# A change to a kernel

A Trainium2 kernel in raw Bass. Each change is traced through the code before it is run; then its result is given, and at the end why.

## The reference

~~~python
import numpy as np
import jax
import jax.numpy as jnp
def _softmax(x, axis=-1):
    return jax.nn.softmax(x, axis=axis)
def _gelu(x):
    return jax.nn.gelu(x, approximate=True)
def _silu(x):
    return jax.nn.silu(x)
def _sigmoid(x):
    return jax.nn.sigmoid(x)
def _layernorm(x, axis=-1, eps=1e-05):
    m = jnp.mean(x, axis=axis, keepdims=True)
    v = jnp.var(x, axis=axis, keepdims=True)
    return (x - m) / jnp.sqrt(v + eps)
def _scatter_add(tgt, idx, src, axis=0):
    return tgt.at[idx].add(src)
def _segment_sum(src, seg, n):
    return jax.ops.segment_sum(src, seg, n)
kernel_name = 'mk_adj_preln_d1_adj_r2_474416'
def setup_inputs(seed: int=0):
    np.random.seed(seed)
    _w = jnp.asarray
    def _rec_inputs():
        import jax
        import jax.numpy as jnp
        _gk = jax.random.key(seed)
        x = -9.806e-05 + 1 * jax.random.normal(jax.random.fold_in(_gk, 1), (4096, 64), jnp.float32)
        _a = jax.random.bernoulli(jax.random.fold_in(_gk, 2), 0.00390625, (4096, 4096))
        _af = _a.astype(jnp.float32)
        adj = _af
        return (x, adj)
    x, adj = _rec_inputs()
    def _L0_gnn_setup():
        import jax, jax.numpy as jnp
        import numpy as np
        N, D_IN, D_OUT = (4096, 64, 64)
        MAX_NEIGH = 100
        DECAY = 0.5
        key = jax.random.key(seed)
        k1, k2, k3, k4 = jax.random.split(key, 4)
        stdv = 1.0 / np.sqrt(D_OUT)
        inputs = {'input': jax.random.normal(k1, (N, D_IN), dtype=jnp.float32), 'adj': jax.random.randint(k2, (N, N), 0, 2).astype(jnp.float32), 'weight': jax.random.uniform(k3, (D_IN, D_OUT), minval=-stdv, maxval=stdv, dtype=jnp.float32), 'bias': jax.random.uniform(k4, (D_OUT,), minval=-stdv, maxval=stdv, dtype=jnp.float32)}
        return inputs
    _L0_gnn_all = _L0_gnn_setup()
    _L0_gnn_in = {k: v for k, v in _L0_gnn_all.items() if k in ('weight', 'bias')}
    del _L0_gnn_all
    return {'x': x, 'adj': adj, 'L0_gnn_weight': _L0_gnn_in['weight'], 'L0_gnn_bias': _L0_gnn_in['bias']}
def reference(x, adj, L0_gnn_weight, L0_gnn_bias):
    import jax
    import jax.numpy as jnp
    def _L0_gnn_ref(input, adj, weight, bias):
        import jax, jax.numpy as jnp
        import numpy as np
        N, D_IN, D_OUT = (4096, 64, 64)
        MAX_NEIGH = 100
        DECAY = 0.5
        support = input @ weight
        mask = (adj != 0).astype(support.dtype)
        rank = jnp.cumsum(mask, axis=1)
        deg = rank[:, -1:]
        k = jnp.minimum(deg, float(MAX_NEIGH))
        pos = rank - (deg - k)
        w = mask * jnp.where(pos > 0, DECAY ** (k - pos), 0.0)
        out = w @ support + bias
        return out
    h = jnp.maximum(_layernorm(x, axis=-1), 0.0)
    x = x + _L0_gnn_ref(h, adj, L0_gnn_weight, L0_gnn_bias)
    return x
_drawn_inputs = setup_inputs
def setup_inputs(seed=0):
    import zlib
    import numpy as np
    out = dict(_drawn_inputs(seed))
    spreads = {}
    factors = {}
    for name, (base, spread) in spreads.items():
        noise = np.random.default_rng([zlib.crc32(name.encode()), seed]).standard_normal(out[name].shape)
        drawn = base * np.exp(spread * noise) if base else spread * noise
        out[name] = jnp.asarray(drawn.astype(out[name].dtype))
    for name, factor in factors.items():
        out[name] = (out[name] * factor).astype(out[name].dtype)
    return out
~~~

## The kernel

This version passes the check below. Lines that stand in the diff are not repeated here, as marked.

~~~python
import concourse.bass as bass
from concourse import mybir
from contextlib import ExitStack
# ... lines 4 to 10 stand in the diff
    N, D = x.shape
# ... lines 12 to 37 stand in the diff
            return ctx.enter_context(nc.sbuf_tensor(name, shape, dt))
        def pb(name, shape, dt):
# ... lines 40 to 441 stand in the diff
    import concourse.bacc as bacc
    from concourse import mybir as mb
    from concourse.bass_utils import run_bass_kernel_spmd
    nc = bacc.Bacc("TRN2", target_bir_lowering=False, num_devices=1)
    arrays, args = {}, []
    for name in _INS:
        a = np.ascontiguousarray(inputs[name])
        arrays[f"in_{name}"] = a
        args.append(nc.dram_tensor(f"in_{name}", a.shape, mb.dt.from_np(a.dtype), kind="ExternalInput").ap())
    shape = inputs["x"].shape
    args.append(nc.dram_tensor("out_0", shape, mb.dt.float32, kind="ExternalOutput").ap())
    gnn_decay_kernel(nc, *args)
    r = run_bass_kernel_spmd(nc, [arrays], core_ids=[0])
    return r.results[0]["out_0"]
~~~

## The check

Each version is built for the chip and then run in the instruction-level simulator with its race detector on. The run must end, and the outputs must be finite and agree with the reference within bounds. A version can fail by a data race, a semaphore race, a deadlock, NaN or inf, wrong values, a read of memory that it has not written, or a refusal by the build. The simulator fills memory that was never written with NaN and refuses most reads of bytes that still belong to an earlier tile.

## Change 1, to the kernel above

~~~diff
--- before.py
+++ after.py
@@ -4,7 +4,10 @@
 def gnn_decay_kernel(nc, x, adj, weight, bias, out):
     fp32 = mybir.dt.float32
     bf16 = mybir.dt.bfloat16
+    fp8 = mybir.dt.float8e5
     i16 = mybir.dt.int16
+    u16 = mybir.dt.uint16
+    u8 = mybir.dt.uint8
     ALU = mybir.AluOpType
     ACT = mybir.ActivationFunctionType
     AX = mybir.AxisListType
@@ -12,26 +15,25 @@
     P = 128
     T = N // P
     NT = N // P
-    GT = 4
-    LOADS = 8
-    NG = NT // GT
-    CHAINS = GT
-    LAG = T // 2
-    AHEAD = 2
+    K = 2
+    H = 2
+    BEATS = T // H
+    NU = NT // K
+    LAG = BEATS // 2
+    LOADS = 6
+    RING = 4
+    ACCS = 3
+    CHAINS = 2
     MAX_NEIGH = 100
     STEP = 128.0
     OWN = 128 * STEP
-    FUSED = 11
-    FUSED_LAST = 16
+    MARK = 4
+    MARK_AS_FP8 = 2.0 ** -14
     SCALE = 2.0 ** (127 - MAX_NEIGH)
     EPS = 1e-5
-    SUMS = 2
-    LEVELS = (T // SUMS).bit_length() - 1
-    RND = 4
-    RT = T // RND
-    ROUNDS = range(RND - 1, -1, -1)
+    Q = T // 4
     adj_t = adj.rearrange("(q n) j -> n q j", n=NT)
-    out_p = out.rearrange("(q m k) d -> m q k d", m=NT // 2, k=2)
+    out_p = out.rearrange("(q m k) d -> m q k d", m=NU, k=K)
     ctx = ExitStack()
     with ctx:
         def sb(name, shape, dt):
@@ -40,402 +42,402 @@
             return ctx.enter_context(nc.psum_tensor(name, shape, dt))
         def sem(name):
             return ctx.enter_context(nc.semaphore(name))
-        adj_f = sb("adj_f", [P, LOADS, N], bf16)
-        masks = sb("masks", [P, 2, GT, N], bf16)
-        part_sums = [sb(f"part_sums{l}", [P, 2 * P, T >> (l + 1)], bf16) for l in range(LEVELS - 1)]
-        sums = sb("sums", [P, 2, GT, P, SUMS], bf16)
-        totals_t = sb("totals_t", [P, 2, GT, P], bf16)
-        scaled = sb("scaled", [P, 2 * P, FUSED_LAST], bf16)
-        w_t = sb("w_t", [P, CHAINS, 2, P], bf16)
+        adj_f = sb("adj_f", [P, LOADS, N], fp32)
+        masks = sb("masks", [P, RING, K, N], u8)
+        part1 = sb("part1", [P, K * P * H, 4], u16)
+        part2 = sb("part2", [P, K * P * H, 2], u16)
+        part3 = sb("part3", [P, K * P * H], u16)
+        sums = sb("sums", [P, RING, K, P, H], bf16)
+        totals_t = sb("totals_t", [P, 2, K, P], bf16)
+        w_t = sb("w_t", [P, CHAINS, 2, K * H * P], bf16)
         support = sb("support", [P, T, 3, D], bf16)
         bias_b = sb("bias_b", [P, D], fp32)
-        sum_a = sb("sum_a", [P, 2, D], fp32)
-        sum_b = sb("sum_b", [P, 2, D], fp32)
+        sum_a = sb("sum_a", [P, K, D], fp32)
+        sum_b = sb("sum_b", [P, K, D], fp32)
         x_sb = sb("x_sb", [P, T, D], fp32)
-        xb = x_sb
         cen = sb("cen", [P, T, D], fp32)
-        h = cen
         h_t = sb("h_t", [P, T // 2, P], fp32)
+        sq = sb("sq", [P, T, D], fp32)
+        scaled = sq
         rest = sb("rest", [P, T, D], fp32)
-        sq = rest
-        row_sum = sb("row_sum", [P, T], fp32)
-        mean = sb("mean", [P, T], fp32)
-        sq_sum = sb("sq_sum", [P, T], fp32)
-        var_eps = sb("var_eps", [P, T], fp32)
-        std, rough, newton_a, newton_b = (sb(n, [P, T], fp32) for n in ("std", "rough", "newton_a", "newton_b"))
-        rstd = sb("rstd", [P, T], fp32)
+        row_sum, mean, sq_sum, var_eps, std, rough, newton_a, newton_b, newton_c, rstd = (
+            sb(n, [P, T], fp32) for n in ("row_sum", "mean", "sq_sum", "var_eps", "std", "rough", "newton_a",
+                                          "newton_b", "newton_c", "rstd"))
+        warm = sb("warm", [P, 1], fp32)
         w2 = sb("w2", [P, P], fp32)
         ident_f = sb("ident_f", [P, P], fp32)
         ident = sb("ident", [P, P], bf16)
+        diag_own = sb("diag_own", [P, P], bf16)
         diag_past = sb("diag_past", [P, P], bf16)
+        diag_sum = sb("diag_sum", [P, P], bf16)
         behind = sb("behind", [P, P], bf16)
-        ones = sb("ones", [P, P], bf16)
-        offset = sb("offset", [P, P], bf16)
         chain = [pb(f"chain{c}", [P, 512], fp32) for c in range(CHAINS)]
-        acc = pb("acc", [P, 2, 2, 512], fp32)
-        def support_ps(n):
-            return (chain[2], chain[3], acc[:, 1, 0, :], acc[:, 1, 1, :])[n]
-        x_loaded = sem("x_loaded")
+        acc = [pb(f"acc{a}", [P, 512], fp32) for a in range(ACCS)]
+        tot = pb("tot", [P, 512], fp32)
+        turned = [pb(f"turned{b}", [P, 512], fp32) for b in range(2)]
+        x_loaded = [sem(f"x_loaded{f}") for f in range(2)]
         bias_loaded = sem("bias_loaded")
         weight_loaded = sem("weight_loaded")
         adj_loaded = [sem(f"adj_loaded{k}") for k in range(LOADS)]
         zeroed = sem("zeroed")
         w2_zeroed = sem("w2_zeroed")
         consts_ready = sem("consts_ready")
-        ln_step = sem("ln_step")
-        sum_ready = sem("sum_ready")
-        mean_ready = sem("mean_ready")
-        cen_ready = sem("cen_ready")
-        sq_ready = sem("sq_ready")
-        std_ready = sem("std_ready")
-        h_ready = sem("h_ready")
+        sum_ready = [sem(f"sum_ready{f}") for f in range(2)]
+        mean_ready = [sem(f"mean_ready{f}") for f in range(2)]
+        cen_ready = [sem(f"cen_ready{f}") for f in range(2)]
+        sq_ready = [sem(f"sq_ready{f}") for f in range(2)]
+        sq_sum_ready = [sem(f"sq_sum_ready{f}") for f in range(2)]
+        ln_step = [sem(f"ln_step{f}") for f in range(2)]
+        std_ready = [sem(f"std_ready{f}") for f in range(2)]
         h_turned = sem("h_turned")
         h_t_ready = sem("h_t_ready")
         support_ps_ready = sem("support_ps_ready")
+        scaled_ready = sem("scaled_ready")
         high_ready = sem("high_ready")
         rest_ready = sem("rest_ready")
+        middle_ready = sem("middle_ready")
         low_ready = sem("low_ready")
-        middle_ready = sem("middle_ready")
+        xb_ready = sem("xb_ready")
         mask_ready = sem("mask_ready")
         halved = sem("halved")
-        scaled_ready = sem("scaled_ready")
-        fused = sem("fused")
         sums_ready = sem("sums_ready")
         totals_turned = sem("totals_turned")
         totals_t_ready = sem("totals_t_ready")
         chain_ready = [sem(f"chain_ready{c}") for c in range(CHAINS)]
         w_ready = [sem(f"w_ready{c}") for c in range(CHAINS)]
-        pair_ready = sem("pair_ready")
+        acc_ready = sem("acc_ready")
         low_added = sem("low_added")
         middle_added = sem("middle_added")
-        xb_ready = sem("xb_ready")
         rows_done = sem("rows_done")
         stored = sem("stored")
+        def part_of(tensor, f):
+            return tensor[:, :, :].rearrange("p (h e t) d -> p e h t d", h=2, e=2)[:, 1 - f]
+        def per_row(tensor, f):
+            return tensor[:, :].rearrange("p (h e t) -> p e h t", h=2, e=2)[:, 1 - f]
+        def spread(tensor, f):
+            return per_row(tensor, f).unsqueeze(3).to_broadcast([P, 2, Q, D])
+        def beats_until(u):
+            return BEATS * (u // CHAINS)
         block = ctx.enter_context(nc.Block())
         @block.sync
         def _(sp):
-            sp.dma_start(x_sb[:, :, :], x.rearrange("(p t) d -> p t d", t=T)).then_inc(x_loaded, 16)
-            with sp.Fori(0, 2 * NG) as q:
-                sp.wait_ge(rows_done, q + 1)
-                sp.dma_start(out_p[q], xb[:, bass.ds(2 * q, 2), :]).then_inc(stored, 16)
-            sp.wait_ge(stored, 16 * 2 * NG)
+            xv = x.rearrange("(p h e t) d -> p e h t d", h=2, e=2, t=Q)
+            for f in range(2):
+                sp.dma_start(part_of(x_sb, f), xv[:, 1 - f]).then_inc(x_loaded[f], 16)
+            for n in range(NT):
+                if n >= LOADS:
+                    sp.wait_ge(mask_ready, n - LOADS + 1)
+                sp.dma_start(adj_f[:, n % LOADS, :], adj_t[n]).then_inc(adj_loaded[n % LOADS], 16)
+            for u in range(NU):
+                sp.wait_ge(rows_done, u + 1)
+                sp.dma_start(out_p[u], x_sb[:, K * u:K * u + K, :]).then_inc(stored, 16)
+            sp.wait_ge(stored, 16 * NU)
         @block.gpsimd
         def _(pool):
+            nc.gpsimd.memset(warm[:, :], 1.0).then_inc(w2_zeroed, 1)
             nc.gpsimd.memset(w2[:, :], 0.0).then_inc(w2_zeroed, 1)
-            for k in range(LOADS):
-                pool.dma_start(adj_f[:, k, :], adj_t[k]).then_inc(adj_loaded[k], 16)
-            nc.gpsimd.memset(ident_f[:, :], 0.0).then_inc(zeroed, 1)
-            nc.gpsimd.memset(ident[:, :], 0.0).then_inc(zeroed, 1)
-            nc.gpsimd.memset(diag_past[:, :], 0.0).then_inc(zeroed, 1)
-            nc.gpsimd.memset(behind[:, :], -STEP / OWN).then_inc(zeroed, 1)
-            nc.gpsimd.memset(ones[:, :], 1.0).then_inc(consts_ready, 1)
-            nc.gpsimd.memset(offset[:, :], -(OWN - MAX_NEIGH * STEP) / P).then_inc(consts_ready, 1)
-            pool.wait_ge(zeroed, 4)
-            for m, value in ((ident_f, 1.0), (ident, 1.0), (diag_past, -(OWN + STEP) / OWN)):
+            for m in (ident_f, ident, diag_own, diag_past, diag_sum):
+                nc.gpsimd.memset(m[:, :], 0.0).then_inc(zeroed, 1)
+            nc.gpsimd.memset(behind[:, :], -STEP / MARK).then_inc(zeroed, 1)
+            pool.wait_ge(zeroed, 6)
+            for m, value in ((ident_f, 1.0), (ident, 1.0), (diag_own, OWN / MARK_AS_FP8),
+                             (diag_past, -(OWN + STEP) / MARK_AS_FP8), (diag_sum, -STEP / MARK)):
                 nc.gpsimd.affine_select(out=m[:, :], in_=m[:, :], compare_op=ALU.not_equal, fill=value, base=0,
                                         pattern=[[-1, P]], channel_multiplier=1).then_inc(consts_ready, 1)
             nc.gpsimd.affine_select(out=behind[:, :], in_=behind[:, :], compare_op=ALU.is_gt, fill=0.0, base=0,
                                     pattern=[[-1, P]], channel_multiplier=1).then_inc(consts_ready, 1)
-            pool.wait_ge(mean_ready, 1)
-            nc.gpsimd.tensor_tensor(cen[:, :, :], x_sb[:, :, :], mean[:, :].unsqueeze(2).to_broadcast([P, T, D]),
-                                    ALU.subtract).then_inc(cen_ready, 1)
-            pool.wait_ge(ln_step, 7)
-            pool.wait_ge(cen_ready, 1)
-            for r in ROUNDS:
-                ts = slice(r * RT, (r + 1) * RT)
-                nc.gpsimd.tensor_tensor(h[:, ts, :], cen[:, ts, :],
-                                        rstd[:, ts].unsqueeze(2).to_broadcast([P, RT, D]),
-                                        ALU.mult).then_inc(h_ready, 1)
-            for n, r in enumerate(ROUNDS):
-                ts = slice(r * RT, (r + 1) * RT)
-                if n:
-                    pool.wait_ge(rest_ready, n + 1)
-                    nc.gpsimd.tensor_copy(support[:, ts, 1, :], rest[:, ts, :]).then_inc(middle_ready, 1)
-                pool.wait_ge(middle_ready, n + 1)
-                nc.gpsimd.tensor_tensor(support[:, ts, 2, :], rest[:, ts, :], support[:, ts, 1, :],
-                                        ALU.subtract).then_inc(low_ready, 1)
+            pool.wait_ge(mean_ready[1], 1)
+            nc.gpsimd.tensor_tensor(part_of(cen, 1), part_of(x_sb, 1), spread(mean, 1),
+                                    ALU.subtract).then_inc(cen_ready[1], 1)
             pool.wait_ge(bias_loaded, 16)
-            nc.gpsimd.tensor_tensor(xb[:, :, :], x_sb[:, :, :],
+            pool.wait_ge(cen_ready[0], 1)
+            pool.wait_ge(cen_ready[1], 1)
+            nc.gpsimd.tensor_tensor(x_sb[:, :, :], x_sb[:, :, :],
                                     bias_b[:, :].unsqueeze(1).to_broadcast([P, NT, D]),
                                     ALU.add).then_inc(xb_ready, 1)
-            with pool.Fori(1, NT // LOADS) as r:
-                for k in range(LOADS):
-                    pool.wait_ge(mask_ready, LOADS * r + (k + 1 - LOADS))
-                    pool.dma_start(adj_f[:, k, :], adj_t[LOADS * r + k]).then_inc(adj_loaded[k], 16)
         @block.scalar
         def _(act):
-            act.wait_ge(w2_zeroed, 1)
+            act.wait_ge(w2_zeroed, 2)
             act.dma_start(w2[0:D, 0:D], weight).then_inc(weight_loaded, 16)
             act.dma_start(w2[D:2 * D, D:2 * D], weight).then_inc(weight_loaded, 16)
             act.dma_start(bias_b[:, :], bias.rearrange("(a d) -> a d", a=1).to_broadcast([P, D]))\
                .then_inc(bias_loaded, 16)
-            act.wait_ge(cen_ready, 1)
-            nc.scalar.activation(sq[:, :, :], cen[:, :, :], ACT.Square).then_inc(sq_ready, 1)
-            act.wait_ge(ln_step, 2)
-            nc.scalar.activation(std[:, :], var_eps[:, :], ACT.Sqrt).then_inc(std_ready, 1)
-            def turn_h(n):
-                r = ROUNDS[n]
-                act.wait_ge(h_turned, n + 1)
-                nc.scalar.activation(h_t[:, 4 * r:4 * r + 4, :],
-                                     acc[:, 1, n % 2, :].rearrange("p (a b) -> p a b", a=4),
+            nc.scalar.activation(warm[:, :], warm[:, :], ACT.Sqrt)
+            def square(f):
+                act.wait_ge(cen_ready[f], 1)
+                nc.scalar.activation(part_of(sq, f), part_of(cen, f), ACT.Square).then_inc(sq_ready[f], 1)
+            def root(f):
+                act.wait_ge(ln_step[f], 1)
+                nc.scalar.activation(per_row(std, f), per_row(var_eps, f), ACT.Sqrt).then_inc(std_ready[f], 1)
+            def turn_h(f, b):
+                act.wait_ge(h_turned, 2 * f + b + 1)
+                at = 8 * b + 4 * (1 - f)
+                nc.scalar.activation(h_t[:, at:at + 4, :], turned[b][:, :].rearrange("p (a b) -> p a b", a=4),
                                      ACT.Relu).then_inc(h_t_ready, 1)
-            def high_part(n):
-                r = ROUNDS[n]
-                act.wait_ge(support_ps_ready, n + 1)
-                nc.scalar.activation(support[:, r * RT:(r + 1) * RT, 0, :],
-                                     support_ps(n).rearrange("p (t d) -> p t d", d=D),
-                                     ACT.Copy, scale=SCALE).then_inc(high_ready, 1)
-            def middle_part(n):
-                ts = slice(ROUNDS[n] * RT, (ROUNDS[n] + 1) * RT)
-                act.wait_ge(rest_ready, n + 1)
-                nc.scalar.activation(support[:, ts, 1, :], rest[:, ts, :], ACT.Copy).then_inc(middle_ready, 1)
-            def turn_out(v, i):
-                b, p = i // 2 % 2, i % 2
-                act.wait_ge(totals_turned, 4 * v + (i + 1))
-                nc.scalar.activation(totals_t[:, b, 2 * p:2 * p + 2, :],
-                                     acc[:, b, p, 0:2 * P].rearrange("p (k i) -> p k i", k=2),
+            def high_part(f):
+                act.wait_ge(scaled_ready, 2 * f + 2)
+                nc.scalar.activation(part_of(support[:, :, 0, :], f), part_of(scaled, f),
+                                     ACT.Copy).then_inc(high_ready, 1)
+            def middle_part(f):
+                act.wait_ge(rest_ready, f + 1)
+                nc.scalar.activation(part_of(support[:, :, 1, :], f), part_of(rest, f),
+                                     ACT.Copy).then_inc(middle_ready, 1)
+            def turn_out(u):
+                act.wait_ge(totals_turned, u + 1)
+                b = u % 2
+                nc.scalar.activation(totals_t[:, b, :, :],
+                                     tot[:, b * K * P:(b + 1) * K * P].rearrange("p (k i) -> p k i", k=K),
                                      ACT.Copy).then_inc(totals_t_ready, 1)
-            def weigh(c, n, slot):
-                act.wait_ge(chain_ready[c], n + 1)
-                nc.scalar.activation(w_t[:, c, slot, :].bitcast(i16), chain[c][:, :P],
-                                     ACT.Relu).then_inc(w_ready[c], 1)
-            def phase(v, i, first, last):
-                for n in range(LAG):
-                    if n == LAG - AHEAD + 1 and i + 1 < 2 * NG:
-                        turn_out(v, i + 1)
-                    for c in range(CHAINS):
-                        m = LAG * (i - c // 2) + n
-                        if not (first and c >= 2) and not (last and c < 2):
-                            weigh(c, 4 * LAG * v + m, m % 2)
-            for n in range(RND):
-                turn_h(n)
-                if n:
-                    high_part(n - 1)
+            def weigh(u, s):
+                c = u % CHAINS
+                act.wait_ge(chain_ready[c], beats_until(u) + s + 1)
+                nc.scalar.activation(w_t[:, c, s % 2, :].bitcast(i16), chain[c][:, :], ACT.Relu,
+                                     bias=MAX_NEIGH * STEP - OWN).then_inc(w_ready[c], 1)
+            square(0)
+            turn_h(0, 1)
+            turn_h(0, 0)
+            root(0)
+            high_part(0)
             middle_part(0)
-            turn_out(0, 0)
-            high_part(RND - 1)
-            phase(0, 0, True, False)
-            for i in (1, 2, 3):
-                phase(0, i, False, False)
-            with act.Fori(0, NG // 2 - 2) as v:
-                for i in (4, 5, 6, 7):
-                    phase(v, i, False, False)
-            for i in range(2 * NG - 4, 2 * NG + 1):
-                phase(0, i, False, i == 2 * NG)
+            turn_out(0)
+            square(1)
+            for g in range(LAG * NU + LAG):
+                if g == 1:
+                    turn_h(1, 1)
+                if g == 2:
+                    turn_h(1, 0)
+                    root(1)
+                if g == 3:
+                    high_part(1)
+                if g == 4:
+                    middle_part(1)
+                if g % LAG == LAG - 1 and g // LAG + 1 < NU:
+                    turn_out(g // LAG + 1)
+                for u in (g // LAG - 1, g // LAG):
+                    if 0 <= u < NU:
+                        weigh(u, g - LAG * u)
         @block.vector
         def _(dve):
-            dve.wait_ge(x_loaded, 16)
-            nc.vector.reduce_sum(row_sum[:, :], x_sb[:, :, :], AX.X).then_inc(sum_ready, 1)
-            dve.wait_ge(sum_ready, 1)
-            nc.vector.tensor_scalar(mean[:, :], row_sum[:, :], 1.0 / D, None, ALU.mult).then_inc(mean_ready, 1)
-            def mask(v, i, h2):
-                b, k, g = i // 2 % 2, i % 2 * 2 + h2, i // 2
-                slot, turn = (2 * i + h2) % LOADS, (2 * i + h2) // LOADS
-                dve.wait_ge(adj_loaded[slot], 16 * v + 16 * (turn + 1))
-                if g >= 2:
-                    dve.wait_ge(chain_ready[k], 2 * T * v + T * (g - 1))
-                nc.vector.tensor_scalar(masks[:, b, k, :], adj_f[:, slot, :], 0.0, OWN,
+            def mask(n):
+                u, k = n // K, n % K
+                dve.wait_ge(adj_loaded[n % LOADS], 16 * (n // LOADS + 1))
+                if u >= RING and k == 0:
+                    dve.wait_ge(chain_ready[u % CHAINS], beats_until(u - RING) + BEATS)
+                nc.vector.tensor_scalar(masks[:, u % RING, k, :], adj_f[:, n % LOADS, :], 0.0, float(MARK),
                                         ALU.not_equal, ALU.mult).then_inc(mask_ready, 1)
-            def tiles(i):
-                b, p = i // 2 % 2, i % 2
-                return masks[:, b, 2 * p:2 * p + 2, :].rearrange("q k (p t) -> q (k p) t", t=T)
-            def halve(v, i, l):
-                b, p = i // 2 % 2, i % 2
-                half = T >> (l + 1)
-                if l:
-                    dve.wait_ge(halved, 4 * (LEVELS - 1) * v + ((LEVELS - 1) * i + l))
-                    src = part_sums[l - 1]
-                else:
-                    dve.wait_ge(mask_ready, 8 * v + 2 * (i + 1))
-                    src = tiles(i)
-                if half == SUMS and i >= 4:
-                    dve.wait_ge(rows_done, 4 * v + (i - 3))
-                if half > SUMS:
-                    nc.vector.tensor_tensor(part_sums[l][:, :, :], src[:, :, 0:half], src[:, :, half:2 * half],
+            def halve(u, l):
+                halves = masks[:, u % RING, :, :].rearrange("q k n -> q (k n)").bitcast(u16)\
+                    .rearrange("q (c t) -> q c t", t=Q)
+                if l == 0:
+                    dve.wait_ge(mask_ready, K * (u + 1))
+                    nc.vector.tensor_tensor(part1[:, :, :], halves[:, :, 0:4], halves[:, :, 4:8],
                                             ALU.add).then_inc(halved, 1)
-                else:
-                    nc.vector.tensor_tensor(sums[:, b, 2 * p:2 * p + 2, :, :].rearrange("q k p s -> q (k p) s"),
-                                            src[:, :, 0:half], src[:, :, half:2 * half],
-                                            ALU.add).then_inc(sums_ready, 1)
-            def scale(v, i, steps):
-                if not (isinstance(v, int) and v == 0 and i == 0):
-                    dve.wait_ge(fused, 4 * v + i)
-                nc.vector.tensor_scalar(scaled[:, :, 0:steps], tiles(i)[:, :, 1:steps + 1], -(OWN + STEP) / OWN, None,
-                                        ALU.mult).then_inc(scaled_ready, 1)
-            def fuse(v, i, steps):
-                m = tiles(i)
-                dve.wait_ge(scaled_ready, 4 * v + (i + 1))
-                nc.vector.tensor_tensor(m[:, :, 0:steps], m[:, :, 0:steps], scaled[:, :, 0:steps],
-                                        ALU.add).then_inc(fused, 1)
-            def combine(v, i, part):
-                b, p = i // 2 % 2, i % 2
-                ps = acc[:, b, p, 0:6 * D].rearrange("q (k s d) -> q k s d", k=2, s=3)
-                rows = xb[:, bass.ds(8 * v + 2 * i, 2), :]
+                if l == 1:
+                    dve.wait_ge(halved, 3 * u + 1)
+                    nc.vector.tensor_tensor(part2[:, :, :], part1[:, :, 0:2], part1[:, :, 2:4],
+                                            ALU.add).then_inc(halved, 1)
+                if l == 2:
+                    dve.wait_ge(halved, 3 * u + 2)
+                    nc.vector.tensor_tensor(part3[:, :], part2[:, :, 0], part2[:, :, 1],
+                                            ALU.add).then_inc(halved, 1)
+                if l == 3:
+                    dve.wait_ge(halved, 3 * u + 3)
+                    if u >= RING:
+                        dve.wait_ge(chain_ready[u % CHAINS], beats_until(u - RING) + 1)
+                    both = part3[:, :].bitcast(u8).rearrange("q (c e) -> q c e", e=2)
+                    nc.vector.tensor_tensor(sums[:, u % RING, :, :, :].rearrange("q k p h -> q (k p h)"),
+                                            both[:, :, 0], both[:, :, 1], ALU.add).then_inc(sums_ready, 1)
+            def combine(u, part):
+                ps = acc[u % ACCS][:, 0:K * 3 * D].rearrange("q (k s d) -> q k s d", k=K, s=3)
+                rows = x_sb[:, K * u:K * u + K, :]
                 if part == 0:
-                    dve.wait_ge(pair_ready, 4 * v + (i + 1))
+                    dve.wait_ge(acc_ready, u + 1)
                     nc.vector.tensor_tensor(sum_a[:, :, :], ps[:, :, 2, :], rows, ALU.add).then_inc(low_added, 1)
                 if part == 1:
-                    dve.wait_ge(low_added, 4 * v + (i + 1))
+                    dve.wait_ge(low_added, u + 1)
                     nc.vector.tensor_tensor(sum_b[:, :, :], ps[:, :, 1, :], sum_a[:, :, :],
                                             ALU.add).then_inc(middle_added, 1)
                 if part == 2:
-                    dve.wait_ge(middle_added, 4 * v + (i + 1))
+                    dve.wait_ge(middle_added, u + 1)
                     nc.vector.tensor_tensor(rows, ps[:, :, 0, :], sum_b[:, :, :], ALU.add).then_inc(rows_done, 1)
-            def rest_part(n):
-                ts = slice(ROUNDS[n] * RT, (ROUNDS[n] + 1) * RT)
-                dve.wait_ge(high_ready, n + 1)
-                nc.vector.scalar_tensor_tensor(
-                    out=rest[:, ts, :], in0=support_ps(n).rearrange("p (t d) -> p t d", d=D), scalar=SCALE,
-                    in1=support[:, ts, 0, :], op0=ALU.mult, op1=ALU.subtract).then_inc(rest_ready, 1)
-            def rstd_rows():
-                dve.wait_ge(sq_ready, 1)
-                nc.vector.reduce_sum(sq_sum[:, :], sq[:, :, :], AX.X).then_inc(ln_step, 1)
-                dve.wait_ge(ln_step, 1)
-                nc.vector.tensor_scalar(var_eps[:, :], sq_sum[:, :], 1.0 / D, EPS, ALU.mult, ALU.add)\
-                    .then_inc(ln_step, 1)
-                dve.wait_ge(std_ready, 1)
-                nc.vector.reciprocal(rough[:, :], std[:, :]).then_inc(ln_step, 1)
-                dve.wait_ge(ln_step, 3)
-                nc.vector.tensor_tensor(newton_a[:, :], rough[:, :], rough[:, :], ALU.mult).then_inc(ln_step, 1)
-                dve.wait_ge(ln_step, 4)
-                nc.vector.tensor_tensor(newton_b[:, :], newton_a[:, :], var_eps[:, :], ALU.mult).then_inc(ln_step, 1)
-                dve.wait_ge(ln_step, 5)
-                nc.vector.tensor_scalar(newton_a[:, :], newton_b[:, :], -0.5, 1.5, ALU.mult, ALU.add)\
-                    .then_inc(ln_step, 1)
-                dve.wait_ge(ln_step, 6)
-                nc.vector.tensor_tensor(rstd[:, :], newton_a[:, :], rough[:, :], ALU.mult).then_inc(ln_step, 1)
-            mask(0, 0, 0)
-            rstd_rows()
-            mask(0, 0, 1)
-            for l in range(LEVELS):
-                halve(0, 0, l)
+            def means(f):
+                dve.wait_ge(x_loaded[f], 16)
+                nc.vector.reduce_sum(per_row(row_sum, f), part_of(x_sb, f), AX.X).then_inc(sum_ready[f], 1)
+                dve.wait_ge(sum_ready[f], 1)
+                nc.vector.tensor_scalar(per_row(mean, f), per_row(row_sum, f), 1.0 / D, None,
+                                        ALU.mult).then_inc(mean_ready[f], 1)
+            def variance(f):
+                dve.wait_ge(sq_ready[f], 1)
+                nc.vector.reduce_sum(per_row(sq_sum, f), part_of(sq, f), AX.X).then_inc(sq_sum_ready[f], 1)
+                dve.wait_ge(sq_sum_ready[f], 1)
+                nc.vector.tensor_scalar(per_row(var_eps, f), per_row(sq_sum, f), 1.0 / D, EPS, ALU.mult,
+                                        ALU.add).then_inc(ln_step[f], 1)
+            def deviation(f):
+                dve.wait_ge(std_ready[f], 1)
+                nc.vector.reciprocal(per_row(rough, f), per_row(std, f)).then_inc(ln_step[f], 1)
+                dve.wait_ge(ln_step[f], 2)
+                nc.vector.tensor_tensor(per_row(newton_a, f), per_row(rough, f), per_row(rough, f),
+                                        ALU.mult).then_inc(ln_step[f], 1)
+                dve.wait_ge(ln_step[f], 3)
+                nc.vector.tensor_tensor(per_row(newton_b, f), per_row(newton_a, f), per_row(var_eps, f),
+                                        ALU.mult).then_inc(ln_step[f], 1)
+                dve.wait_ge(ln_step[f], 4)
+                nc.vector.tensor_scalar(per_row(newton_c, f), per_row(newton_b, f), -0.5 * SCALE, 1.5 * SCALE,
+                                        ALU.mult, ALU.add).then_inc(ln_step[f], 1)
+                dve.wait_ge(ln_step[f], 5)
+                nc.vector.tensor_tensor(per_row(rstd, f), per_row(newton_c, f), per_row(rough, f),
+                                        ALU.mult).then_inc(ln_step[f], 1)
+            def scale(f):
+                dve.wait_ge(ln_step[f], 6)
+                for b in range(2):
+                    dve.wait_ge(support_ps_ready, 2 * f + 2 - b)
+                    ts = slice(T // 2 * b + Q * (1 - f), T // 2 * b + Q * (2 - f))
+                    nc.vector.tensor_tensor(scaled[:, ts, :], acc[1 + b][:, :].rearrange("p (t d) -> p t d", d=D),
+                                            rstd[:, ts].unsqueeze(2).to_broadcast([P, Q, D]),
+                                            ALU.mult).then_inc(scaled_ready, 1)
+            def rest_part(f):
+                dve.wait_ge(high_ready, f + 1)
+                nc.vector.tensor_tensor(part_of(rest, f), part_of(scaled, f), part_of(support[:, :, 0, :], f),
+                                        ALU.subtract).then_inc(rest_ready, 1)
+            def low_part(f):
+                dve.wait_ge(middle_ready, f + 1)
+                nc.vector.tensor_tensor(part_of(support[:, :, 2, :], f), part_of(rest, f),
+                                        part_of(support[:, :, 1, :], f), ALU.subtract).then_inc(low_ready, 1)
+            means(0)
+            nc.vector.tensor_tensor(part_of(cen, 0), part_of(x_sb, 0), spread(mean, 0),
+                                    ALU.subtract).then_inc(cen_ready[0], 1)
+            means(1)
+            mask(0)
+            variance(0)
+            deviation(0)
+            scale(0)
+            rest_part(0)
+            mask(1)
+            low_part(0)
+            for l in range(4):
+                halve(0, l)
+            mask(2)
+            variance(1)
+            deviation(1)
+            mask(3)
+            scale(1)
+            for l in range(4):
+                halve(1, l)
+                if l == 0:
+                    rest_part(1)
                 if l == 2:
-                    rest_part(0)
-            rest_part(1)
-            def pair(v, i):
-                mask(v, i, 0)
-                if i == 1:
-                    rest_part(2)
-                mask(v, i, 1)
-                for l in range(LEVELS):
-                    halve(v, i, l)
-                    if i == 1 and l == 0:
-                        rest_part(3)
-                    if i >= 4 and l < 3:
-                        combine(v, i - 4, l)
-                    if l == 1:
-                        scale(v, i - 1, FUSED)
-                    if l == 2:
-                        fuse(v, i - 1, FUSED)
-            for i in (1, 2, 3):
-                pair(0, i)
+                    low_part(1)
             dve.wait_ge(xb_ready, 1)
-            with dve.Fori(0, NG // 2 - 1) as v:
-                for i in (4, 5, 6, 7):
-                    pair(v, i)
-            scale(NG // 2 - 1, 3, FUSED_LAST)
-            fuse(NG // 2 - 1, 3, FUSED_LAST)
-            for i in range(4):
+            for u in range(2, NU + 2):
+                for k in range(K):
+                    if u < NU:
+                        mask(K * u + k)
+                for l in range(4):
+                    if u < NU:
+                        halve(u, l)
+                    if u >= 4 and l < 3:
+                        combine(u - 4, l)
+            for u in (NU - 2, NU - 1):
                 for part in range(3):
-                    combine(NG // 2 - 1, i, part)
+                    combine(u, part)
         @block.tensor
         def _(pe):
-            pe.wait_ge(consts_ready, 6)
-            def turn_h(n):
-                pe.wait_ge(h_ready, n + 1)
-                if n >= 2:
-                    pe.wait_ge(h_t_ready, n - 1)
+            def turn_h(f, b):
+                pe.wait_ge(cen_ready[f], 1)
+                if f:
+                    pe.wait_ge(h_t_ready, 2 - b)
                 for q in range(4):
-                    t = ROUNDS[n] * RT + 2 * q
-                    last = nc.tensor.transpose(acc[:, 1, n % 2, q * P:(q + 1) * P],
-                                               h[:, t:t + 2, :].rearrange("p t d -> p (t d)"), ident_f[:, :])
+                    t = T // 2 * b + Q * (1 - f) + 2 * q
+                    last = nc.tensor.transpose(turned[b][:, q * P:(q + 1) * P],
+                                               cen[:, t:t + 2, :].rearrange("p t d -> p (t d)"), ident_f[:, :])
                 last.then_inc(h_turned, 1)
-            def make_support(n):
-                pe.wait_ge(h_t_ready, n + 1)
+            def make_support(f, b):
+                pe.wait_ge(h_t_ready, 2 * f + 2 - b)
+                if f:
+                    pe.wait_ge(scaled_ready, 2)
                 for q in range(4):
-                    last = nc.tensor.matmul(support_ps(n)[:, q * P:(q + 1) * P], h_t[:, 4 * ROUNDS[n] + q, :],
+                    last = nc.tensor.matmul(acc[1 + b][:, q * P:(q + 1) * P], h_t[:, 8 * b + 4 * (1 - f) + q, :],
                                             w2[:, :], start=True, stop=True)
                 last.then_inc(support_ps_ready, 1)
+            def turn_totals(u):
+                pe.wait_ge(sums_ready, u + 1)
+                for k in range(K):
+                    at = (u % 2 * K + k) * P
+                    for h in range(H):
+                        last = nc.tensor.matmul(tot[:, at:at + P], sums[:, u % RING, k, :, h], ident[:, :],
+                                                start=(k == 0 and h == 0), stop=(h == H - 1), skip_group_check=True)
+                last.then_inc(totals_turned, 1)
+            def column(u, k, t):
+                return masks[:, u % RING, k, :].bitcast(fp8).rearrange("q (p t) -> q p t", t=T)[:, :, t]
+            def base(u):
+                c, b = u % CHAINS, u % 2
+                pe.wait_ge(totals_t_ready, u + 1)
+                if u >= CHAINS:
+                    pe.wait_ge(w_ready[c], beats_until(u))
+                of = chain[c][:, :].rearrange("p (k h i) -> p h k i", k=K, h=H)
+                for h in range(H):
+                    nc.tensor.matmul(of[:, h], behind[:, :], totals_t[:, b, :, :],
+                                     start=(h == 0), stop=False, skip_group_check=True)
+                for k in range(K):
+                    nc.tensor.matmul(of[:, 1, k], sums[:, u % RING, k, :, 1], diag_sum[:, :],
+                                     start=False, stop=False, skip_group_check=True)
+            def count(u, s):
+                c = u % CHAINS
+                if s == 0:
+                    base(u)
+                else:
+                    pe.wait_ge(w_ready[c], beats_until(u) + s)
+                for k in range(K):
+                    for h in range(H):
+                        t = T - 1 - BEATS * h - s
+                        at = (k * H + h) * P
+                        if s:
+                            nc.tensor.matmul(chain[c][:, at:at + P], column(u, k, t + 1), diag_past[:, :],
+                                             start=False, stop=False, skip_group_check=True)
+                        last = nc.tensor.matmul(chain[c][:, at:at + P], column(u, k, t), diag_own[:, :],
+                                                start=False, stop=True, skip_group_check=True)
+                last.then_inc(chain_ready[c], 1)
+            def product(u, s):
+                c, a = u % CHAINS, u % ACCS
+                if u == 0 and s % Q == 0:
+                    pe.wait_ge(low_ready, s // Q + 1)
+                if s == 0 and u >= ACCS:
+                    pe.wait_ge(rows_done, u - ACCS + 1)
+                if s == BEATS - 1:
+                    pe.wait_ge(w_ready[c], beats_until(u) + BEATS)
+                for k in range(K):
+                    for h in range(H):
+                        t = T - 1 - BEATS * h - s
+                        at = (k * H + h) * P
+                        last = nc.tensor.matmul(acc[a][:, k * 3 * D:(k + 1) * 3 * D], w_t[:, c, s % 2, at:at + P],
+                                                support[:, t, :, :].rearrange("p s d -> p (s d)"),
+                                                start=(s == 0 and k == 0 and h == 0),
+                                                stop=(s == BEATS - 1 and h == H - 1), skip_group_check=True)
+                if s == BEATS - 1:
+                    last.then_inc(acc_ready, 1)
+            pe.wait_ge(consts_ready, 6)
+            turn_h(0, 1)
+            turn_h(0, 0)
             pe.wait_ge(weight_loaded, 32)
-            for n in range(RND):
-                turn_h(n)
-                if n:
-                    make_support(n - 1)
-            def turn_totals(u, j, p):
-                q = 2 * j + p
-                pe.wait_ge(sums_ready, 4 * u + (q + 1))
-                for k in (2 * p, 2 * p + 1):
-                    at = k % 2 * P
-                    for n in range(SUMS):
-                        last = nc.tensor.matmul(acc[:, j % 2, p, at:at + P], sums[:, j % 2, k, :, n], ident[:, :],
-                                                start=(k % 2 == 0 and n == 0), stop=(n == SUMS - 1),
-                                                skip_group_check=True)
-                last.then_inc(totals_turned, 1)
-            def columns(b, c, s):
-                return masks[:, b, c, :].rearrange("q (p t) -> q p t", t=T)[:, :, T - 1 - s]
-            def count(u, j, c, s):
-                b = j % 2
-                steps = FUSED_LAST if j == NG - 1 and c >= 2 else FUSED
-                if s == 0:
-                    pe.wait_ge(totals_t_ready, 4 * u + (2 * j + c // 2 + 1))
-                if not (isinstance(u, int) and u == 0 and j == 0 and s == 0):
-                    pe.wait_ge(w_ready[c], 2 * T * u + (T * j + s))
-                if s == T - steps:
-                    pe.wait_ge(fused, 4 * u + (2 * j + c // 2 + 1))
-                if s == 0:
-                    nc.tensor.matmul(chain[c][:, :P], behind[:, :], totals_t[:, b, c, :],
-                                     start=True, stop=False, skip_group_check=True)
-                    nc.tensor.matmul(chain[c][:, :P], offset[:, :], ones[:, :],
-                                     start=False, stop=False, skip_group_check=True)
-                elif s < T - steps:
-                    nc.tensor.matmul(chain[c][:, :P], columns(b, c, s - 1), diag_past[:, :],
-                                     start=False, stop=False, skip_group_check=True)
-                nc.tensor.matmul(chain[c][:, :P], columns(b, c, s), ident[:, :],
-                                 start=False, stop=True, skip_group_check=True).then_inc(chain_ready[c], 1)
-            def product(b, c, s):
-                at = c % 2 * 3 * D
-                mm = nc.tensor.matmul(acc[:, b, c // 2, at:at + 3 * D], w_t[:, c, s % 2, :],
-                                      support[:, T - 1 - s, :, :].rearrange("p s d -> p (s d)"),
-                                      start=(s == 0 and c % 2 == 0), stop=(s == T - 1), skip_group_check=True)
-                if s == T - 1 and c % 2:
-                    mm.then_inc(pair_ready, 1)
-            def beat(u, j, c, s, first):
-                count(u, j, c, s)
-                if s:
-                    if first and c < 2 and (s - 1) % RT == 0:
-                        pe.wait_ge(low_ready, (s - 1) // RT + 1)
-                    product(j % 2, c, s - 1)
-                elif not first:
-                    product(1 - j % 2, c, T - 1)
-            def group(u, j, first, after):
-                for s in range(T):
-                    if s == LAG - AHEAD:
-                        turn_totals(u, j, 1)
-                    if s == T - AHEAD and after:
-                        turn_totals(u, j + 1, 0)
-                    for c in (0, 1):
-                        beat(u, j, c, s, first)
-                    for c in (2, 3):
-                        if s >= LAG:
-                            beat(u, j, c, s - LAG, first)
-                        elif not first:
-                            beat(u, j - 1, c, s + T - LAG, False)
-            turn_totals(0, 0, 0)
-            make_support(RND - 1)
-            group(0, 0, True, True)
-            with pe.Fori(0, NG // 2 - 1) as u:
-                for j in (1, 2):
-                    group(u, j, False, True)
-            group(0, NG - 1, False, False)
-            for c in (0, 1):
-                pe.wait_ge(w_ready[c], NG * T)
-                product(1, c, T - 1)
-            for s in range(T - LAG, T):
-                for c in (2, 3):
-                    beat(0, NG - 1, c, s, False)
-            for c in (2, 3):
-                pe.wait_ge(w_ready[c], NG * T)
-                product(1, c, T - 1)
+            make_support(0, 1)
+            make_support(0, 0)
+            turn_totals(0)
+            for g in range(LAG * NU + LAG + 1):
+                if g == 1:
+                    turn_h(1, 1)
+                    turn_h(1, 0)
+                if g == 3:
+                    make_support(1, 1)
+                    make_support(1, 0)
+                if g % LAG == LAG - 2 and g // LAG + 1 < NU:
+                    turn_totals(g // LAG + 1)
+                for u in (g // LAG - 2, g // LAG - 1, g // LAG):
+                    s = g - LAG * u
+                    if 0 <= u < NU:
+                        if s < BEATS:
+                            count(u, s)
+                        if 1 <= s <= BEATS:
+                            product(u, s - 1)
 _INS = ["x", "adj", "L0_gnn_weight", "L0_gnn_bias"]
 def kernel(**inputs):
     import numpy as np
~~~

### Trace

1. The diff in order.
   - Constants: K=2, H=2, BEATS=16, NU=16, LAG=8, LOADS=6, RING=4, ACCS=3, CHAINS=2, Q=8. MARK=4 replaces mask value OWN.
   - Buffers: fp32 `adj_f`, u8 `masks`, u16 `part1..3`, `sums` as a ring of 4, `scaled = sq`, `warm`, new diagonals.
   - PSUM: chain 2, acc 3, tot 1, turned 2.
   - Semaphores: layernorm ones split by half f. `acc_ready` is new, and `fused` is gone.
   - SP takes the adj loads. Pool keeps the constants, one centring and the bias add. ACT, DVE and PE are rewritten.

2. Space. `adj_f` 98304 + `masks` 32768 + parts 7168 + `sums` 4096 + `totals_t` 1024 + `w_t` 4096 + `support` 12288 + five 8192 buffers + about 4900 of small ones gives about 205,600 bytes. The replaced version totals about 211,700, so this is smaller. PSUM is 8 single-bank tensors, exactly 8 banks.

3. Mask coding. Byte 4 as e5m2 is exponent 1, mantissa 0, so 2^-14, which is `MARK_AS_FP8`. `diag_own` is 2^28, and `diag_past` is -129·2^21; both fit bf16's 8 significant bits. Products are 16384 and -16512.

4. Can u16 sums carry between bytes? Each 16-byte half is 8 u16 words. A byte reaches at most 32, a word 8224, below the 2^24 exactness bound that the Trainium skill's Vector page gives. `both[:, :, 0] + both[:, :, 1]` is at most 64. No carry occurs.

5. Chain value. `behind` keeps -32 where partition > column, so `base` gives -128 times the later blocks' count. `h=0` covers t=31..16, and `h=1` covers 15..0 with `sums[..., 1]` through `diag_sum` adding the upper half. Bias is 12800-16384 = -3584. A neighbour gives 128·(100-later), as bf16 bits 2^(100-later-127); a non-neighbour is negative and goes to 0. `newton_c` carries SCALE=2^27, so the product is 2^-later, matching the reference.

6. Accumulate flags. In `base`, `start=(h == 0)` clears the bank; h=1 finds clear bits and overwrites; later writes add. `product` starts only at s=k=h=0; k=1's columns 192..383 are overwritten first, then added to. `turn_totals` starts at k=h=0, clearing bits in both halves of `tot`, but the other half's group is finished.

7. Does PE write `tot` while ACT reads the same bank? `turn_totals(1)` comes at g=6, after `base(0)` waited `totals_t_ready >= 1`. In general the turn for u+1 is at g=8u+6, after `base(u)` at g=8u. That wait separates them.

8. `w_t` slots. `weigh(u,s)` waits `chain_ready[c] >= beats_until(u)+s+1`. `count(u,s)` follows `product(u,s-2)` in PE order, and the skill says matmuls complete in program order. Across units, `product(u-2,15)` at g=8u precedes `count(u,0)` because the loop visits `g // LAG - 2` first.

9. Layernorm order. PE turns (0,1) then (0,0). ACT's `turn_h(0,1)` waits `h_turned >= 2` and `turn_h(0,0)` waits 1, which looks reversed. For b=1 it over-waits, and the second is then already covered. For f=1 the waits are 4 then 3, and PE issues both turns at g=1 needing `cen_ready[1]` and `h_t_ready` 1 and 2. This is slow but safe.

10. Startup cycles. DVE `deviation(1)` needs `root(1)` at ACT g=2, behind `weigh(0,0..1)` and `turn_h(1,*)`. PE supplies these with masks 0 and 1, `low_ready` 1 and `cen_ready[1]`, all earlier. `scale(1)` needs `make_support(1,*)` at PE g=3; ACT has done `turn_h(1,0)` at g=2. `high_part(1)` at g=3 and `middle_part(1)` at g=4 feed DVE's `rest_part(1)` and `low_part(1)`; `halve(1,3)` then feeds PE g=6. No cycle closes.

11. Banks acc[1], acc[2] are support scratch until `scale(1)`. `product(1,0)` at g=9 has no wait of its own. `product(0,8)` precedes it at g=9 and waits `low_ready >= 2`, which follows ACT's `scaled_ready >= 4`. Unit 0's s=0..7 uses t 31..24 and 15..8, exactly half f=0.

12. Steady state. u=4's mask waits `chain_ready[0] >= 16`, reached at g=15. `product(3,0)` at g=25 waits `rows_done >= 1`; `combine(0)` in DVE's u=4 needs `acc_ready` from g=16. Generally DVE iteration u+1 needs PE only up to g=8u-8, before g=8u+1. At the end g=136 issues `product(15,15)`; the tail combines 14 and 15. SP waits 256.

13. Reuse. `masks` slot: all counts of u-4 waited. `sums`: `beats_until(u - RING) + 1` implies `base(u-4)` ended. `totals_t[b]`: `turn_out(u)` follows `totals_turned`, issued after `base(u-2)`. `adj_f`: load 6 waits `mask_ready >= 1`, so each slot semaphore has one DMA in flight. `part3` is rewritten by (u+1,2) after waiting on (u+1,1), which follows (u,3) in DVE's strict FIFO.

14. x_sb and sq. Pool's in-place bias add waits `cen_ready` 0 and 1, after every raw read; DVE waits `xb_ready` before combining. `scaled` overwrites `sq` only after `ln_step >= 6`, past the variance read. Output rows q*32+2u+k match `out_p`.

15. Operand rules. GpSimd touches no PSUM. The fp32 adj load on SP has no cast now, so HWDGE suits it. Each DVE operation reads at most one PSUM tensor. Relu with a float `bias=` of -3584 rests on the skill's statement that ACTIVATE takes immediate bias; whether the builder accepts this literal is not shown. Mixing an fp8 stationary operand with bf16 moving is also not refused by anything stated.

16. Weighing: no race, cycle or value fault was met. The riskiest access is `product(1,0)` overwriting acc[1], closed by `pe.wait_ge(low_ready, s // Q + 1)`. The remaining risk is a build refusal over the literal bias or the mixed dtypes. The forecast is a pass.

Verdict before the run: it passes the check (chance of passing: 72 in 100).

### Result

The version failed with a data race.

~~~text
RaceCondition: Single-core race (core 0)
READ(mean) without proper synchronization with prior op WRITE(mean) which is DVE instruction #2, but this READ is only synchronized with DVE instructions through #1.
Prior Instruction I-758 : DVE TensorScalarPtr wait:S[sum_ready0]>=1 out=[dt.float32@mean_set+8:[[32, 128], [16, 2], [1, 8]]] in=[dt.float32@row_sum_set+8:[[32, 128], [16, 2], [1, 8]], 0.015625] op0=AluOpType.mult reverse0=False op1=AluOpType.bypass reverse1=False apply_transpose=False is_tensor_scalar_addr=False is_scalar_tensor_tensor=False is_tensor_tensor_scan=False negate_second_output=False  update:S[mean_ready0]++1
Current Instruction I-759 : DVE TensorTensor out=[dt.float32@cen_set+512:[[2048, 128], [1024, 2], [1, 512]]] in=[dt.float32@x_sb_set+512:[[2048, 128], [1024, 2], [1, 512]], dt.float32@mean_set+8:[[32, 128], [16, 2], [1, 8], [0, 64]]] op=AluOpType.subtract  update:S[cen_ready0]++1
~~~

## Trying a fix

The READ of `mean` is the `cen` subtraction, I-759. The WRITE is I-758, DVE instruction #2, the `tensor_scalar` that ends `means(0)`. `means(0)` waits `sum_ready[0]` between its two operations, which covers only instruction #1. The second one increments `mean_ready[0]`, but no printed line waits on that semaphore, and the subtraction follows at once. The replaced version centred on Pool behind `pool.wait_ge(mean_ready, 1)`; the change moved half 0 to DVE without that wait. DVE program order does not make a just-written result visible. A repair must supply a DVE wait for the mean's completion, or an explicit drain, if this read stays on DVE. Half 1 has its wait on Pool; the other DVE read-after-writes are covered by their own counters or through ACT's. Waiting directly after `means(0)` leaves `means(1)` free of it.

~~~diff
--- before.py
+++ after.py
@@ -305,4 +305,5 @@
                                         part_of(support[:, :, 1, :], f), ALU.subtract).then_inc(low_ready, 1)
             means(0)
+            dve.wait_ge(mean_ready[0], 1)
             nc.vector.tensor_tensor(part_of(cen, 0), part_of(x_sb, 0), spread(mean, 0),
                                     ALU.subtract).then_inc(cen_ready[0], 1)
~~~

`mean_ready[0]` gets exactly one increment, from the instruction that writes the half being read, so the wait for 1 orders I-759 after I-758 and cannot deadlock. No space or other count changes. The race stopped the run early, so the u8-to-fp8 masks, the PSUM grouping and the startup order of `scale(1)` are still unproven by a run. Their recount shows no fault, which leaves a pass likely. Chance of passing: 85 in 100.

The patched version passed the check.

The run confirms that the wait removes the reported race and that no second fault shows in the check; the patched version was not run on a chip. The patch cures the fault and gives up no part of the change. One phrase is loose to the point of being false: "leaves `means(1)` free of it". `means(1)` stands behind the wait in DVE order; it is only spared a wait of its own on `mean_ready[1]`.

## Why change 1 failed

Off TensorE, a same-engine read-after-write between compute instructions needs a wait that covers the producer's completion, or an explicit drain. The Trainium skill's Vector page says that the DRAIN does not make it safe. A chip would likely be harmed too: that page measured stale reads on trn2 between consecutive DVE operations, though not for this exact pair, a 16-element result read back as a broadcast tensor.

The trace in hindsight. Step 14 claimed the ordering of `x_sb` and `sq`, and step 10 treated `cen_ready[1]` as given, but no step visited the producer of `cen` for f=0. Step 1 noted only "one centring" on Pool. The DVE half was never traced.

The printed code shows that program order on DVE is not relied on for a read-after-write elsewhere: `means` waits on `sum_ready[f]` between its own two DVE instructions, and `deviation` waits on `ln_step[f]` before each dependent step.

Step 9's finding that the `h_turned` waits of 2 then 1 are slow but safe holds on recount, and the patched version passed with them unchanged. The `support_ps_ready` waits in `scale` name exactly the count that each bank needs; taking b=0 first only delays b=1. Step 16's "no race" is false.

To carry over. When a compute operation moves onto the engine that produces its input (TensorE apart), check that some wait, direct or through another engine, or an explicit drain, still orders the consumer after the producer's completion; program order on the engine does not.
